# A change to a kernel

A Trainium2 kernel in raw Bass. Each change is traced through the code before it is run; then its result is given, and at the end why.

## The inputs

From the reference program:

~~~python
kernel_name = 'mk_seq_preln_d1_jaxref_r4_9ed6d1'
_drawn_inputs = setup_inputs
def setup_inputs(seed: int=0):
    np.random.seed(seed)
    _w = jnp.asarray
    def _L0_attn_setup():
        import jax, jax.numpy as jnp
        import numpy as np
        DIM = 256
        HEADS = 16
        DIM_HEAD = 64
        DIM_INNER = HEADS * DIM_HEAD
        def rms_norm(x, gamma):
            eps = 1e-12
            norm = jnp.maximum(jnp.linalg.norm(x, axis=-1, keepdims=True), eps)
            return x / norm * x.shape[-1] ** 0.5 * (gamma + 1.0)
        key = jax.random.key(seed)
        k1, k2, k3 = jax.random.split(key, 3)
        x = jax.random.normal(k1, (2, 512, DIM), dtype=jnp.float32)
        gamma = jnp.zeros((DIM,), dtype=jnp.float32)
        w_qkv = jax.random.normal(k2, (DIM, DIM_INNER * 3), dtype=jnp.float32) * DIM ** (-0.5)
        w_out = jax.random.normal(k3, (DIM_INNER, DIM), dtype=jnp.float32) * DIM_INNER ** (-0.5)
        return {'x': x, 'gamma': gamma, 'w_qkv': w_qkv, 'w_out': w_out}
    _L0_attn_in = _L0_attn_setup()
    def _L0_ffn_setup():
        import jax, jax.numpy as jnp
        import numpy as np
        NUM_EXPERTS = 8
        TOP_K = 2
        key = jax.random.key(seed)
        ks = jax.random.split(key, 4)
        B, S, H, F = (4, 1024, 256, 1024)
        x = jax.random.normal(ks[0], (B, S, H), dtype=jnp.float32)
        router_w = jax.random.normal(ks[1], (H, NUM_EXPERTS), dtype=jnp.float32) * 0.02
        w1 = jax.random.normal(ks[2], (H, F), dtype=jnp.float32) * 0.02
        b1 = jnp.zeros((F,), dtype=jnp.float32)
        w2 = jax.random.normal(ks[3], (F, H), dtype=jnp.float32) * 0.02
        b2 = jnp.zeros((H,), dtype=jnp.float32)
        return {'x': x, 'router_w': router_w, 'w1': w1, 'b1': b1, 'w2': w2, 'b2': b2}
    _L0_ffn_in = _L0_ffn_setup()
    _d = {'L0_attn_x': _L0_attn_in['x'], 'L0_attn_gamma': _L0_attn_in['gamma'], 'L0_attn_w_qkv': _L0_attn_in['w_qkv'], 'L0_attn_w_out': _L0_attn_in['w_out'], 'L0_ffn_router_w': _L0_ffn_in['router_w'], 'L0_ffn_w1': _L0_ffn_in['w1'], 'L0_ffn_b1': _L0_ffn_in['b1'], 'L0_ffn_w2': _L0_ffn_in['w2'], 'L0_ffn_b2': _L0_ffn_in['b2']}
    _x0 = _d['L0_attn_x']
    _d['L0_attn_x'] = jax.random.normal(jax.random.fold_in(jax.random.key(seed), 1), (8, 512, 256), dtype=_x0.dtype)
    del _x0
    return _d
def setup_inputs(seed=0):
    import zlib
    import numpy as np
    out = dict(_drawn_inputs(seed))
    spreads = {'L0_attn_gamma': (0.0, 0.416), 'L0_ffn_b1': (0.0, 0.1), 'L0_ffn_b2': (0.0, 0.1)}
    factors = {'L0_ffn_router_w': 8.0}
    for name, (base, spread) in spreads.items():
        noise = np.random.default_rng([zlib.crc32(name.encode()), seed]).standard_normal(out[name].shape)
        drawn = base * np.exp(spread * noise) if base else spread * noise
        out[name] = jnp.asarray(drawn.astype(out[name].dtype))
    for name, factor in factors.items():
        out[name] = (out[name] * factor).astype(out[name].dtype)
    return out
~~~

## The kernel

This version passes the check below. Parts that the changes do not touch are left out, as marked.

~~~python
from contextlib import ExitStack
import concourse.bass as bass
from concourse import mybir
F32 = mybir.dt.float32
F32R = mybir.dt.float32r
ALU = mybir.AluOpType
ACT = mybir.ActivationFunctionType
AX = mybir.AxisListType
P = 128
B, SEQ, D = 8, 512, 256
HEADS, DH = 16, 64
INNER = HEADS * DH
FF = 1024
EXPERTS = 8
TT = SEQ // P
KT = D // P
FT = FF // P
PAIRS = HEADS // 2
NPAIR = B * PAIRS
NHEAD = B * HEADS
NUNIT = 2 * NHEAD
SPB = 2 * HEADS
LN_EPS = 1e-5
RMS_EPS = 1e-12
SCALE = DH ** -0.5
FIRST_SLOT = -15
LAST_SLOT = NUNIT + 3
FFN_LN_SLOT = NUNIT - 5
PS_SCORE = (0, 2)
PS_PT = 4
PS_OUT = 6
PS_AUX = 7
PS_UP = (0, 1)
PS_XT = 2
PS_ROUTER = 4
PS_LAST_OUT = 7
PS_DOWN = (5, 6)
def plan_aux():
    plan, index = {}, {}
    def add(slot, *task):
        index[task] = len(index)
        plan.setdefault(slot, []).append((index[task], *task))
    for slot in range(FIRST_SLOT, LAST_SLOT + 1):
        b, rel = divmod(slot, SPB)
# ... lines 45 to 49 left out
            add(slot, "v", (slot + 3) // 8, rel % 8 - 5)
        if slot in (1, 2):
            add(slot, "v", 0, slot - 1)
        if rel in (25, 26) and b + 1 < B:
            add(slot, "xt", b + 1, rel - 25)
        if rel in (25, 26) and 0 <= b:
            add(slot, "out", 2 * b, rel - 25)
        if rel in (1, 2) and 0 < b:
            add(slot, "out", 2 * b - 2, rel + 1)
        if rel in (9, 10, 17, 18) and 0 < b < B:
# ... lines 60 to 63 left out
def layer_kernel(nc, x, gamma_cols, w_qkv, w_out, router_w, w1, b1_cols, w2, b2_rows, ident, out):
    aux_at, aux_index, last_out = plan_aux()
    x_v = x.rearrange("b (p t) d -> b p t d", t=TT)
    out_v = out.rearrange("b (p t) d -> b p t d", t=TT)
    x1_dram = nc.dram_tensor("x1_scratch", (B, P, TT, D), F32, kind="Internal").ap()
# ... lines 69 to 73 left out
    with ExitStack() as ctx:
        def sb(name, shape, dt, scope=ctx):
            return scope.enter_context(nc.sbuf_tensor(name, shape, dt))
        def sem(name):
            return ctx.enter_context(nc.semaphore(name))
        ps = ctx.enter_context(nc.psum_tensor("ps", [P, 8, 512], F32))
# ... lines 80 to 84 left out
        gain = sb("gain", [P, KT], F32)
        gamma_sb = sb("gamma_sb", [P, KT], F32)
        b1_sb = sb("b1_sb", [P, FT], F32)
# ... lines 88 to 101 left out
        xn = sb("xn", [P, TT, D], F32)
        xT = [sb("xT_hi", [P, KT, SEQ], F32R), sb("xT_lo", [P, KT, SEQ], F32R)]
        QL, QH, KH, KL = range(4)
        nat = sb("nat", [P, 4, SEQ], F32R)
        NPROB = 3
# ... lines 107 to 109 left out
        NSTACK = 3
# ... lines 111 to 115 left out
        NATT = 7
# ... lines 117 to 121 left out
        f_x1 = [xin[:, :, :], prob[:, 0, :].rearrange("p (t d) -> p t d", t=TT), xres[:, :, :]]
        f_x2 = xn
        f_xT = [(xT[0], nat[:, 0:2]), (xT[1], nat[:, 2:4])]
        f_h = [prob[:, 1, 0:SEQ], prob[:, 1, SEQ:2 * SEQ], prob[:, 2, 0:SEQ]]
        f_hT = [p[:, :, :, :].rearrange("p a k q -> p (a k) q") for p in pT]
# ... lines 127 to 152 left out
        s_wlo_pool = sem("weights_lo_pool")
# ... lines 154 to 156 left out
        s_pow = sem("powers_ready")
        s_xn = sem("xn_ready")
        s_score = sem("scores_done")
        s_max = sem("rowmax_done")
        s_exp = sem("exp_done")
# ... lines 162 to 166 left out
        s_pv = sem("pv_done")
# ... lines 168 to 173 left out
        s_aux = sem("aux_block_done")
        s_stack = [sem(f"head_stacked{i}") for i in range(NSTACK)]
        s_x1 = sem("x1_stored")
        s_fx1 = [sem(f"f_x1_loaded{i}") for i in range(3)]
        s_fx2 = sem("f_x2_ready")
        s_fxt = sem("f_x2_transposed")
        s_fxthi = sem("f_xT_hi")
        s_fxtlo = sem("f_xT_lo")
# ... lines 182 to 187 left out
        s_up = sem("up_done")
        s_gelu = sem("gelu_done")
        s_hhi = sem("hidden_hi")
        s_hlo = sem("hidden_lo")
        s_down = sem("down_done")
# ... lines 193 to 196 left out
        EARLY_BANKS = (7, 6, 4, 5, 7)
        def aux_bank(block_no):
            return EARLY_BANKS[block_no] if block_no < len(EARLY_BANKS) else PS_AUX
        N_CONST = 5
        N_CHUNKS = 12
        def weight_chunk(i):
            if i < 6:
                cols, k = i // 2, i % 2
                c = slice(cols * INNER, (cols + 1) * INNER)
                return wqkv_v[:, k, c], [w[:, k, c] for w in wqkv]
            if i < 8:
                c = slice((i - 6) * 4, (i - 6) * 4 + 4)
                return wout_v[:, c, :], [w[:, c, :].rearrange("p k n -> p (k n)") for w in wout]
            if i < 10:
                return w1_v[:, i - 8, :], [w[:, i - 8, :] for w in w1s]
            c = slice((i - 10) * 4, (i - 10) * 4 + 4)
            return w2_v[:, c, :], [w[:, c, :].rearrange("p k n -> p (k n)") for w in w2s]
        stage_of = [0, 1, 2, 3, 0, 1] + [3] * (N_CHUNKS - 6)
        nth_in_stage = [stage_of[:i].count(stage_of[i]) for i in range(N_CHUNKS)]
        POOL_CHUNKS = (2, 3)
        slot_of_chunks = {-8: [0, 1, 2, 3], -3: [4, 5], 12: [6], 18: [7]}
        slot_of_chunks.update({NUNIT - 6 + i: [8 + i] for i in range(4)})
        def weight_stage(i):
            return prob[:, stage_of[i], :] if stage_of[i] < NPROB else wstage[:, :]
        def wait_weight_loaded(eng, i):
            eng.wait_ge(s_wload[stage_of[i]], 16 * (nth_in_stage[i] + 1))
        def wait_weight_split(eng, i):
            if i in POOL_CHUNKS:
                eng.wait_ge(s_wlo_pool, i - POOL_CHUNKS[0] + 1)
            else:
                eng.wait_ge(s_wlo, i + 1 - sum(j < i for j in POOL_CHUNKS))
        def load_weight(sp, i):
            if nth_in_stage[i]:
                wait_weight_split(sp, max(j for j in range(i) if stage_of[j] == stage_of[i]))
            sp.dma_start(weight_stage(i), weight_chunk(i)[0]).then_inc(s_wload[stage_of[i]], 16)
        def weight_slots(slot):
            return slot_of_chunks.get(slot, [])
        def ln_task(slot):
            if slot >= FFN_LN_SLOT:
                return (B, slot - FFN_LN_SLOT) if slot - FFN_LN_SLOT < 6 else None
            b, step = divmod(slot - 17, SPB)
            return (b + 1, step) if step < 7 and 0 <= b + 1 < B else None
        def stack_loads_before(slot_of_stack, head):
            return 48 * (head // NSTACK + 1)
        @block.sync
        def _(sp):
# ... lines 243 to 254 left out
            for slot in range(FIRST_SLOT, LAST_SLOT + 1):
                b, rel = divmod(slot, SPB)
                if rel == 24 and b + 2 < B:
                    sp.wait_ge(s_xn, b + 2)
                    sp.dma_start(xin[:, :, :], x_v[b + 2]).then_inc(s_x, 16)
                if rel == 19 and 1 <= b < B:
                    sp.wait_ge(s_aux, aux_index[("out", 2 * b - 1, TT - 1)] + 1)
                    sp.dma_start(x1_dram[b - 1], xres[:, :, :]).then_inc(s_x1, 16)
                if rel == 20 and 0 <= b < B:
                    if b >= 1:
                        sp.wait_ge(s_x1, 16 * b)
                    sp.dma_start(xres[:, :, :], x_v[b]).then_inc(s_xres, 16)
                pair = (slot + 3) // 4
# ... lines 268 to 276 left out
                        sp.dma_start(dst[0:DH, 0:3, :], src[:, QH:KL + 1, :]).then_inc(s_stack[i], 16)
                        sp.dma_start(dst[DH:P, 0:1, :], src[:, QL:QL + 1, :]).then_inc(s_stack[i], 16)
                        sp.dma_start(dst[DH:P, 1:3, :], src[:, KH:KL + 1, :]).then_inc(s_stack[i], 16)
                if slot == FFN_LN_SLOT:
                    sp.wait_ge(s_xn, B)
                    sp.wait_ge(s_x1, 16)
                    sp.dma_start(f_x1[0], x1_dram[0]).then_inc(s_fx1[0], 16)
                for i in weight_slots(slot - 2):
                    if i + 1 in range(7, N_CHUNKS):
                        load_weight(sp, i + 1)
            def load_x1(c):
                sp.dma_start(f_x1[c % 3], x1_dram[c]).then_inc(s_fx1[c % 3], 16)
            def store_out(c, part):
                sp.wait_ge(s_fo, 2 * c + part + 1)
                sp.dma_start(out_v[c][:, 2 * part:2 * part + 2], f_o[:, c % 2, 2 * part:2 * part + 2])\
                    .then_inc(s_out[c % 2], 16)
            sp.wait_ge(s_pt, NUNIT)
            load_x1(1)
            sp.wait_ge(s_score, NUNIT)
# ... lines 296 to 308 left out
        def _(pe):
            def products(dst, stationary, moving, first, last):
                terms = [(0, 0), (1, 0), (0, 1)]
                for n, (i, j) in enumerate(terms):
                    ins = pe.matmul(dst, stationary[i], moving[j], start=first and n == 0,
                                    stop=last and n == len(terms) - 1)
                return ins
            def scores(n):
                head, half = divmod(n, 2)
                i = head % NSTACK
                if half == 0:
                    pe.wait_ge(s_stack[i], stack_loads_before(i, head))
                if n >= 2:
                    pe.wait_ge(s_exp, n - 1)
                for j in range(2):
                    q0 = (2 * half + j) * P
                    dst = ps[:, PS_SCORE[n % 2] + j, :]
                    pe.matmul(dst, stack[:, i, 0, q0:q0 + P], stack[:, i, 1, :], start=True, stop=False)
                    ins = pe.matmul(dst, stack[:, i, 0, q0:q0 + P], stack[:, i, 2, :], start=False, stop=True)
                ins.then_inc(s_score, 1)
            def transpose_prob(n):
                pe.wait_ge(s_prob, n + 1)
                if n >= 1:
                    pe.wait_ge(s_ptlo, n)
                for j in range(2):
                    for k in range(TT):
                        ins = pe.transpose(ps[:, PS_PT + j, k * P:(k + 1) * P],
                                           prob[:, n % NPROB, j * SEQ + k * P:j * SEQ + (k + 1) * P],
                                           identity[:, :])
                ins.then_inc(s_pt, 1)
            def weighted_values(head, part):
                quad = head // 4
                if part == 0:
                    pe.wait_ge(s_ptlo, 2 * head + 2)
                    pe.wait_ge(s_aux, aux_index[("v", quad, 1)] + 1)
                    if head >= 1:
                        pe.wait_ge(s_head, head)
                for k in range(TT):
                    ins = pe.matmul(ps[:, PS_OUT, :], vbuf[:, quad % 2, k, head % 4, :],
                                    pT[part][:, head % 2, k, :], start=part == 0 and k == 0,
                                    stop=part == 1 and k == TT - 1)
                if part == 1:
                    ins.then_inc(s_pv, 1)
            def aux(block_no, kind, *args):
                done = block_no if block_no >= len(EARLY_BANKS) else min(block_no // 2 * 2, 2)
                if done:
                    pe.wait_ge(s_aux, done)
                bank = ps[:, aux_bank(block_no), :]
                if kind == "xt":
                    b, k = args
                    pe.wait_ge(s_xn, b + 1)
                    if b == 0:
                        pe.wait_ge(s_const, 16 * N_CONST)
                    for t in range(TT):
                        ins = pe.transpose(bank[:, t * P:(t + 1) * P], xn[:, t, k * P:(k + 1) * P],
                                           identity[:, :])
                elif kind in "qk":
                    pair, = args
                    base = (kind == "k") * INNER + pair % PAIRS * P
                    wait_weight_split(pe, 1 if kind == "q" else 3)
                    if kind == "k":
                        pe.wait_ge(s_whi, 4)
                    for k in range(KT):
                        ins = products(bank, [w[:, k, base:base + P] for w in wqkv],
                                       [v[:, k, :] for v in xT], k == 0, k == KT - 1)
                elif kind == "v":
                    quad, part = args
                    base = 2 * INNER + quad % (PAIRS // 2) * 4 * DH
                    wait_weight_split(pe, 5)
                    for t in range(2):
                        c = (2 * part + t) * P
                        for k in range(KT):
                            ins = products(bank[:, t * D:(t + 1) * D], [v[:, k, c:c + P] for v in xT],
                                           [w[:, k, base:base + 4 * DH] for w in wqkv], k == 0, k == KT - 1)
                elif kind == "out":
                    half, tile = args
                    wait_weight_split(pe, 7)
                    pe.wait_ge(s_att, 4 * half + 4)
                    for j in range(4):
                        pair = 4 * half + j
                        ins = products(bank[:, 0:D],
                                       [a[:, pair % NATT, tile * P:(tile + 1) * P] for a in attT],
                                       [w[:, pair % PAIRS, :] for w in wout], j == 0, j == 3)
                ins.then_inc(s_auxfull, 1)
            def transpose_x2(c):
                pe.wait_ge(s_fx2, c + 1)
                if c == 0:
                    pe.wait_ge(s_exp, NUNIT)
                else:
                    pe.wait_ge(s_fxtlo, c)
                for k in range(KT):
                    for t in range(TT):
                        ins = pe.transpose(ps[:, PS_XT + k, t * P:(t + 1) * P],
                                           f_x2[:, t, k * P:(k + 1) * P], identity[:, :])
                ins.then_inc(s_fxt, 1)
            def route(c):
                pe.wait_ge(s_fxtlo, c + 1)
                if c >= 1:
                    pe.wait_ge(s_frs, c)
                for k in range(KT):
                    for part in range(2):
                        ins = pe.matmul(ps[0:2 * EXPERTS, PS_ROUTER, :], rw_parts[:, k, :],
                                        f_xT[part][c % 2][:, k, :], start=k == 0 and part == 0,
                                        stop=k == KT - 1 and part == 1)
                ins.then_inc(s_frm, 1)
            def transpose_logits(c):
                pe.wait_ge(s_flt, c + 1)
                for t in range(TT):
                    ins = pe.transpose(ps[:, PS_ROUTER, t * 2 * EXPERTS:(t + 1) * 2 * EXPERTS],
                                       r_logitT[:, t * P:(t + 1) * P], identity[0:2 * EXPERTS, 0:2 * EXPERTS])
                ins.then_inc(s_frt, 1)
            def up(c, f):
                n = c * FT + f
                if n >= 2:
                    pe.wait_ge(s_gelu, n - 1)
                for k in range(KT):
                    ins = products(ps[:, PS_UP[n % 2], :], [w[:, k, f * P:(f + 1) * P] for w in w1s],
                                   [v[c % 2][:, k, :] for v in f_xT], k == 0, k == KT - 1)
                ins.then_inc(s_up, 1)
            def down(c, tile):
                part, t = divmod(tile, 2)
                if c >= 1 and t == 0:
                    pe.wait_ge(s_fy, 2 * (c - 1) + part + 1)
                for f in range(FT):
                    if tile == 0:
                        pe.wait_ge(s_hlo, c * FT + f + 1)
                    ins = products(ps[:, PS_DOWN[part], t * D:(t + 1) * D],
                                   [h[:, f, tile * P:(tile + 1) * P] for h in f_hT],
                                   [w[:, f, :] for w in w2s], f == 0, f == FT - 1)
                if t == 1:
                    ins.then_inc(s_down, 1)
            for slot in range(FIRST_SLOT, LAST_SLOT + 1):
                if 0 <= slot < NUNIT:
                    scores(slot)
                for block_of_aux in aux_at.get(slot, []):
                    aux(*block_of_aux)
                if 0 <= slot - 2 < NUNIT:
                    transpose_prob(slot - 2)
                if slot == NUNIT + 1:
                    transpose_x2(0)
                if 0 <= (slot - 4) // 2 < NHEAD:
                    weighted_values(*divmod(slot - 4, 2))
            route(0)
            wait_weight_split(pe, N_CHUNKS - 1)
            for c in range(B):
                for f in range(FT):
                    up(c, f)
                    if c == 0 and f == 0:
                        transpose_logits(0)
                if c == 0:
                    for block_of_out in last_out:
                        aux(*block_of_out)
                if c + 1 < B:
                    transpose_x2(c + 1)
                down(c, 0)
                down(c, 1)
# ... lines 465 to 471 left out
        def _(act):
            def aux_hi(block_no, kind, *args):
                act.wait_ge(s_auxfull, block_no + 1)
                bank = ps[:, aux_bank(block_no), :]
                if kind == "xt":
                    ins = act.activation(xT[0][:, args[1], :], bank, ACT.Copy, scale=gain[:, args[1]:args[1] + 1])
                elif kind == "q":
                    pair, = args
                    for head in (2 * pair - 2, 2 * pair - 1):
                        if head >= 0:
                            act.wait_ge(s_stack[head % NSTACK], stack_loads_before(head % NSTACK, head))
                    ins = act.activation(nat[:, QH, :], bank, ACT.Copy, scale=SCALE)
                elif kind == "k":
# ... lines 485 to 488 left out
                                         bank.rearrange("p (t h d) -> p t h d", t=2, h=4), ACT.Copy)
                ins.then_inc(s_auxhi, 1)
            def x2_hi(c):
                act.wait_ge(s_fxt, c + 1)
                act.activation(f_xT[0][c % 2][:, :, :], ps[:, PS_XT:PS_XT + 2, :], ACT.Copy).then_inc(s_fxthi, 1)
            for slot in range(FIRST_SLOT, LAST_SLOT + 1):
                if slot == NUNIT + 2:
                    x2_hi(0)
                for i in weight_slots(slot):
                    wait_weight_loaded(act, i)
                    act.activation(weight_chunk(i)[1][0], weight_stage(i), ACT.Copy).then_inc(s_whi, 1)
                for block_of_aux in aux_at.get(slot, []):
                    if block_of_aux[1] != "out":
# ... lines 502 to 515 left out
                if 0 <= n < NUNIT:
                    act.wait_ge(s_max, n + 1)
                    if n >= NPROB:
                        act.wait_ge(s_pt, n - NPROB + 1)
                    for j in range(2):
                        ins = act.activation(prob[:, n % NPROB, j * SEQ:(j + 1) * SEQ],
                                             ps[:, PS_SCORE[n % 2] + j, :], ACT.Exp,
                                             bias=negmax[:, n % 4, j:j + 1], accum_out=rowsum[:, n % 4, j:j + 1])
                    ins.then_inc(s_exp, 1)
            def copy_logits(c):
                act.wait_ge(s_frm, c + 1)
                act.activation(r_logitT[:, :], ps[0:2 * EXPERTS, PS_ROUTER, :], ACT.Copy).then_inc(s_flt, 1)
            def router_exp(c):
                act.wait_ge(s_frs, c + 1)
                act.activation(r_exp[:, :, :], r_shift[:, :, :], ACT.Exp).then_inc(s_fre, 1)
            copy_logits(0)
            for c in range(B):
                for f in range(FT):
                    n = c * FT + f
                    act.wait_ge(s_up, n + 1)
                    if n >= 3:
                        act.wait_ge(s_hlo, n - 2)
                    act.activation(f_h[n % 3], ps[:, PS_UP[n % 2], :], ACT.Gelu_apprx_tanh,
                                   bias=b1_sb[:, f:f + 1]).then_inc(s_gelu, 1)
                if c == 0:
                    router_exp(0)
                if c + 1 < B:
# ... lines 543 to 546 left out
        def _(pool):
            pool.memset(half_pos[:, :], 0.5).then_inc(s_half, 1)
            pool.memset(half_neg[:, :], -0.5).then_inc(s_half, 1)
            pool.wait_ge(s_half, 2)
            def powers(n):
                pool.wait_ge(s_var, n + 1)
                pool.tensor_tensor(ln_std[:, :], ln_mv[:, :, 1], half_pos[:, :], ALU.pow)
                pool.tensor_tensor(ln_rstd[:, :], ln_veps[:, :], half_neg[:, :], ALU.pow).then_inc(s_pow, 1)
            def times(dst, src, scalar):
                return pool.tensor_scalar(dst, src, scalar, 1.0, ALU.mult, ALU.mult)
            for slot in range(FIRST_SLOT, LAST_SLOT + 2):
                n = slot - 1
                if 0 <= n < NUNIT:
                    pool.wait_ge(s_inv, n + 1)
                    for j in range(2):
                        p = prob[:, n % NPROB, j * SEQ:(j + 1) * SEQ]
# ... lines 563 to 567 left out
                for i in weight_slots(slot):
                    if i in POOL_CHUNKS:
                        pool.wait_ge(s_whi, i + 1)
                        hi_part, lo_part = weight_chunk(i)[1]
                        pool.tensor_tensor(lo_part, weight_stage(i), hi_part, ALU.subtract).then_inc(s_wlo_pool, 1)
                pair, r = divmod(slot - 8, 4)
                if r == 0 and 0 <= pair < NPAIR:
                    pool.wait_ge(s_head, 2 * pair + 2)
                    if pair >= NATT:
                        pool.wait_ge(s_aux, aux_index[("out", (pair - NATT) // 4, TT - 1)] + 1)
                    pool.tensor_scalar(attT[0][:, pair % NATT, :], att32[:, :], 1.0, 1.0, ALU.mult, ALU.mult)\
                        .then_inc(s_atthi, 1)
                    pool.wait_ge(s_atthi, pair + 1)
                    pool.tensor_tensor(attT[1][:, pair % NATT, :], att32[:, :], attT[0][:, pair % NATT, :],
                                       ALU.subtract).then_inc(s_att, 1)
            for c in range(B):
                for f in range(FT):
                    n = c * FT + f
                    pool.wait_ge(s_gelu, n + 1)
                    if c >= 1 and f == 0:
                        pool.wait_ge(s_down, 2 * c)
                    pool.tensor_scalar(f_hT[0][:, f, :], f_h[n % 3], 1.0, 1.0, ALU.mult, ALU.mult)\
                        .then_inc(s_hhi, 1)
                    if c == 0 and f == 4:
                        powers(B + 1)
                if c + 2 < B:
                    powers(B + c + 2)
        @block.vector
        def _(dve):
            chain = [0]
            def link(ins):
                chain[0] += 1
                ins.then_inc(s_dve, 1)
                dve.wait_ge(s_dve, chain[0])
            def statistics_step(src, t, last):
                link(dve.bn_stats(ln_stats[:, t, :], src))
                link(dve.bn_aggr(ln_mv[:, t, :], ln_stats[:, t, :]))
                if last:
                    dve.tensor_scalar(ln_veps[:, :], ln_mv[:, :, 1], LN_EPS, None, ALU.add).then_inc(s_var, 1)
            def attention_scale():
                root = float(D) ** 0.5
                link(dve.scalar_tensor_tensor(ln_norm[:, 0, :], ln_std[:, :], root, ln_rstd[:, :],
                                              ALU.mult, ALU.mult))
                link(dve.tensor_scalar(ln_norm[:, 1, :], ln_norm[:, 0, :], RMS_EPS, None, ALU.max))
                link(dve.reciprocal(ln_norm[:, 2, :], ln_norm[:, 1, :]))
                link(dve.scalar_tensor_tensor(ln_scale[:, :], ln_rstd[:, :], root, ln_norm[:, 2, :],
                                              ALU.mult, ALU.mult))
            def normalise(dst, src, t, scale):
                return dve.tensor_scalar(dst, src, ln_mv[:, t, 0:1], scale[:, t:t + 1], ALU.subtract, ALU.mult)
            def lo(dst, full, hi, scale=None):
                if scale is None:
                    return dve.tensor_tensor(dst, full, hi, ALU.subtract)
                return dve.scalar_tensor_tensor(dst, full, scale, hi, ALU.mult, ALU.subtract)
            def aux_done(block_no, kind, *args):
                bank = ps[:, aux_bank(block_no), :]
                if kind == "out":
                    half, tile = args
                    dve.wait_ge(s_auxfull, block_no + 1)
                    if half % 2 == 0:
                        dve.wait_ge(s_xres, 16 * (half // 2 + 1))
                    else:
                        dve.wait_ge(s_aux, aux_index[("out", half - 1, tile)] + 1)
                    dve.tensor_tensor(xres[:, tile, :], bank[:, 0:D], xres[:, tile, :], ALU.add)\
                        .then_inc(s_aux, 1)
                    return
                hi_no = sum(1 for k in range(block_no + 1) if aux_kind[k] != "out")
                dve.wait_ge(s_auxhi, hi_no)
                if kind == "xt":
                    k = args[1]
                    ins = lo(xT[1][:, k, :], bank, xT[0][:, k, :], gain[:, k:k + 1])
                elif kind == "q":
                    ins = lo(nat[:, QL, :], bank, nat[:, QH, :], SCALE)
                elif kind == "k":
                    ins = lo(nat[:, KL, :], bank, nat[:, KH, :])
                else:
                    quad, part = args
                    v = vbuf[:, quad % 2, 2 * part:2 * part + 2, :, :]
                    ins = lo(v[:, :, :, DH:2 * DH], bank.rearrange("p (t h d) -> p t h d", t=2, h=4),
                             v[:, :, :, 0:DH])
                ins.then_inc(s_aux, 1)
            aux_kind = [task[0] for task in aux_index]
            def ffn_stats(c, t):
                if t == 0:
                    dve.wait_ge(s_fx1[c % 3], 16 * (c // 3 + 1))
                statistics_step(f_x1[c % 3][:, t, :], t, t == TT - 1)
            def ffn_normalise(c):
                dve.wait_ge(s_pow, B + c + 1)
                if c >= 1:
                    dve.wait_ge(s_fxt, c)
                for t in range(TT):
                    ins = normalise(f_x2[:, t, :], f_x1[c % 3][:, t, :], t, ln_rstd)
                ins.then_inc(s_fx2, 1)
            def ffn_split(c):
                dve.wait_ge(s_fxthi, c + 1)
                lo(f_xT[1][c % 2][:, :, :], ps[:, PS_XT:PS_XT + 2, :], f_xT[0][c % 2][:, :, :]).then_inc(s_fxtlo, 1)
            for slot in range(FIRST_SLOT, LAST_SLOT + 1):
                n = slot
                if 0 <= n < NUNIT:
                    dve.wait_ge(s_score, n + 1)
# ... lines 667 to 669 left out
                if 0 <= n < NUNIT:
                    dve.wait_ge(s_exp, n + 1)
                    dve.reciprocal(rowinv[:, n % 4, :], rowsum[:, n % 4, :]).then_inc(s_inv, 1)
                for block_of_aux in aux_at.get(slot, []):
                    aux_done(*block_of_aux)
                n = slot - 2
                if 0 <= n < NUNIT:
# ... lines 677 to 679 left out
                        "p k (j q) -> p j k q", j=2) for p in pT]
                    lo(part[1], ps[:, PS_PT:PS_PT + 2, :].rearrange("p j (k q) -> p j k q", k=TT),
                       part[0]).then_inc(s_ptlo, 1)
                if slot == NUNIT + 2:
                    ffn_split(0)
                head, part = divmod(slot - 4, 2)
                if part == 1 and 0 <= head < NHEAD:
                    dve.wait_ge(s_vlo, head + 1)
                    if head >= 2 and head % 2 == 0:
                        dve.wait_ge(s_att, head // 2)
                    dve.tensor_tensor(att32[head % 2 * DH:(head % 2 + 1) * DH, :], ps[0:DH, PS_OUT, :],
                                      vlo_part[:, :], ALU.add).then_inc(s_head, 1)
                if slot == -9:
                    dve.wait_ge(s_const, 16 * N_CONST)
                    dve.tensor_scalar(gain[:, :], gamma_sb[:, :], 1.0, None, ALU.add)
                    link(dve.tensor_copy(rw_parts[:, :, 0:EXPERTS], rw_sb[:, :, :]))
# ... lines 696 to 703 left out
                if task:
# ... lines 705 to 714 left out
                    elif step == 5:
                        dve.wait_ge(s_pow, b + 1)
                        attention_scale()
                    elif step == 6:
                        for t in range(TT):
                            ins = normalise(xn[:, t, :], xb[:, t, :], t, ln_scale)
                        ins.then_inc(s_xn, 1)
            def routing_shift(c):
                dve.wait_ge(s_frt, c + 1)
                logits = ps[:, PS_ROUTER, 0:TT * 2 * EXPERTS].rearrange("p (t e) -> p t e", t=TT)
                link(dve.tensor_copy(r_half[:, :, :], logits[:, :, EXPERTS:]))
                link(dve.tensor_tensor(r_logit[:, :, :], logits[:, :, 0:EXPERTS], r_half[:, :, :], ALU.add))
                link(dve.tensor_reduce(r_max[:, :], r_logit[:, :, :], AX.X, ALU.max))
                dve.tensor_tensor(r_shift[:, :, :], r_logit[:, :, :],
                                  r_max[:, :].unsqueeze(2).broadcast_to((P, TT, EXPERTS)),
                                  ALU.subtract).then_inc(s_frs, 1)
# ... lines 731 to 758 left out
                                                   f_x1[c % 3][:, tile, :], ALU.mult, ALU.add)
                ins.then_inc(s_fo, 1)
            for c in range(B):
                for f in range(FT):
                    n = c * FT + f
                    dve.wait_ge(s_hhi, n + 1)
                    lo(f_hT[1][:, f, :], f_h[n % 3], f_hT[0][:, f, :]).then_inc(s_hlo, 1)
                    if c == 0 and f == 0:
                        routing_shift(0)
                    if c == 0 and 1 <= f <= TT:
                        ffn_stats(1, f - 1)
                    if c == 0 and f == 6:
                        ffn_normalise(1)
                if c == 0:
                    for block_of_out in last_out:
                        aux_done(*block_of_out)
# ... lines 775 to 786 left out
def kernel(**inputs):
# ... lines 788 to 790 left out
    get = lambda name: np.asarray(inputs[name])
# ... lines 792 to 805 left out
    args = [nc.dram_tensor(k, v.shape, mybir.dt.from_np(v.dtype), kind="ExternalInput").ap()
            for k, v in arrays.items()]
    out = nc.dram_tensor("out_y", (B, SEQ, D), F32, kind="ExternalOutput").ap()
# ... lines 809 to 812 left out
~~~

## The check

Each version is built for the chip and then run in the instruction-level simulator with its race detector on. The run must end, and the outputs must be finite and agree with the reference within bounds. A version can fail by a data race, a semaphore race, a deadlock, NaN or inf, wrong values, a read of memory that it has not written, or a refusal by the build. The simulator fills memory that was never written with NaN and refuses most reads of bytes that still belong to an earlier tile.

## Change 1, to the kernel above

~~~diff
--- before.py
+++ after.py
@@ -25,7 +25,8 @@
 SCALE = DH ** -0.5
 FIRST_SLOT = -15
 LAST_SLOT = NUNIT + 3
-FFN_LN_SLOT = NUNIT - 5
+UP_SLOT = NUNIT
+TAIL_UPS = 4
 PS_SCORE = (0, 2)
 PS_PT = 4
 PS_OUT = 6
@@ -50,7 +51,7 @@
             add(slot, "v", (slot + 3) // 8, rel % 8 - 5)
         if slot in (1, 2):
             add(slot, "v", 0, slot - 1)
-        if rel in (25, 26) and b + 1 < B:
+        if rel in (25, 26) and 0 <= b + 1 <= B:
             add(slot, "xt", b + 1, rel - 25)
         if rel in (25, 26) and 0 <= b:
             add(slot, "out", 2 * b, rel - 25)
@@ -213,16 +214,17 @@
             return w2_v[:, c, :], [w[:, c, :].rearrange("p k n -> p (k n)") for w in w2s]
         stage_of = [0, 1, 2, 3, 0, 1] + [3] * (N_CHUNKS - 6)
         nth_in_stage = [stage_of[:i].count(stage_of[i]) for i in range(N_CHUNKS)]
-        POOL_CHUNKS = (2, 3)
+        POOL_CHUNKS = (2, 3, 8, 9, 10, 11)
         slot_of_chunks = {-8: [0, 1, 2, 3], -3: [4, 5], 12: [6], 18: [7]}
-        slot_of_chunks.update({NUNIT - 6 + i: [8 + i] for i in range(4)})
+        slot_of_chunks.update({NUNIT - 7: [8], NUNIT - 6: [9], NUNIT - 4: [10], NUNIT - 2: [11]})
+        HIDDEN_SLOTS = [UP_SLOT + 2, UP_SLOT + 3]
         def weight_stage(i):
             return prob[:, stage_of[i], :] if stage_of[i] < NPROB else wstage[:, :]
         def wait_weight_loaded(eng, i):
             eng.wait_ge(s_wload[stage_of[i]], 16 * (nth_in_stage[i] + 1))
         def wait_weight_split(eng, i):
             if i in POOL_CHUNKS:
-                eng.wait_ge(s_wlo_pool, i - POOL_CHUNKS[0] + 1)
+                eng.wait_ge(s_wlo_pool, POOL_CHUNKS.index(i) + 1)
             else:
                 eng.wait_ge(s_wlo, i + 1 - sum(j < i for j in POOL_CHUNKS))
         def load_weight(sp, i):
@@ -232,10 +234,12 @@
         def weight_slots(slot):
             return slot_of_chunks.get(slot, [])
         def ln_task(slot):
-            if slot >= FFN_LN_SLOT:
-                return (B, slot - FFN_LN_SLOT) if slot - FFN_LN_SLOT < 6 else None
             b, step = divmod(slot - 17, SPB)
-            return (b + 1, step) if step < 7 and 0 <= b + 1 < B else None
+            return (b + 1, step) if step < 7 and 0 <= b + 1 <= B else None
+        def aux_of(slot):
+            blocks = aux_at.get(slot, [])
+            cut = len(blocks) if slot < 0 else 1
+            return blocks[:cut], blocks[cut:]
         def stack_loads_before(slot_of_stack, head):
             return 48 * (head // NSTACK + 1)
         @block.sync
@@ -257,6 +261,10 @@
                 if rel == 24 and b + 2 < B:
                     sp.wait_ge(s_xn, b + 2)
                     sp.dma_start(xin[:, :, :], x_v[b + 2]).then_inc(s_x, 16)
+                if rel == 24 and b + 2 == B:
+                    sp.wait_ge(s_xn, B)
+                    sp.wait_ge(s_x1, 16)
+                    sp.dma_start(f_x1[0], x1_dram[0]).then_inc(s_fx1[0], 16)
                 if rel == 19 and 1 <= b < B:
                     sp.wait_ge(s_aux, aux_index[("out", 2 * b - 1, TT - 1)] + 1)
                     sp.dma_start(x1_dram[b - 1], xres[:, :, :]).then_inc(s_x1, 16)
@@ -277,12 +285,8 @@
                         sp.dma_start(dst[0:DH, 0:3, :], src[:, QH:KL + 1, :]).then_inc(s_stack[i], 16)
                         sp.dma_start(dst[DH:P, 0:1, :], src[:, QL:QL + 1, :]).then_inc(s_stack[i], 16)
                         sp.dma_start(dst[DH:P, 1:3, :], src[:, KH:KL + 1, :]).then_inc(s_stack[i], 16)
-                if slot == FFN_LN_SLOT:
-                    sp.wait_ge(s_xn, B)
-                    sp.wait_ge(s_x1, 16)
-                    sp.dma_start(f_x1[0], x1_dram[0]).then_inc(s_fx1[0], 16)
-                for i in weight_slots(slot - 2):
-                    if i + 1 in range(7, N_CHUNKS):
+                for i in weight_slots(slot - 1):
+                    if 6 < i + 1 < N_CHUNKS:
                         load_weight(sp, i + 1)
             def load_x1(c):
                 sp.dma_start(f_x1[c % 3], x1_dram[c]).then_inc(s_fx1[c % 3], 16)
@@ -356,7 +360,10 @@
                 bank = ps[:, aux_bank(block_no), :]
                 if kind == "xt":
                     b, k = args
-                    pe.wait_ge(s_xn, b + 1)
+                    if b < B:
+                        pe.wait_ge(s_xn, b + 1)
+                    else:
+                        pe.wait_ge(s_fx2, 1)
                     if b == 0:
                         pe.wait_ge(s_const, 16 * N_CONST)
                     for t in range(TT):
@@ -390,19 +397,22 @@
                                        [a[:, pair % NATT, tile * P:(tile + 1) * P] for a in attT],
                                        [w[:, pair % PAIRS, :] for w in wout], j == 0, j == 3)
                 ins.then_inc(s_auxfull, 1)
+            def wait_x2_split(c):
+                if c == 0:
+                    pe.wait_ge(s_aux, aux_index[("xt", B, KT - 1)] + 1)
+                else:
+                    pe.wait_ge(s_fxtlo, c)
             def transpose_x2(c):
                 pe.wait_ge(s_fx2, c + 1)
-                if c == 0:
-                    pe.wait_ge(s_exp, NUNIT)
-                else:
-                    pe.wait_ge(s_fxtlo, c)
+                if c >= 2:
+                    pe.wait_ge(s_fxtlo, c - 1)
                 for k in range(KT):
                     for t in range(TT):
                         ins = pe.transpose(ps[:, PS_XT + k, t * P:(t + 1) * P],
                                            f_x2[:, t, k * P:(k + 1) * P], identity[:, :])
                 ins.then_inc(s_fxt, 1)
             def route(c):
-                pe.wait_ge(s_fxtlo, c + 1)
+                wait_x2_split(c)
                 if c >= 1:
                     pe.wait_ge(s_frs, c)
                 for k in range(KT):
@@ -419,6 +429,10 @@
                 ins.then_inc(s_frt, 1)
             def up(c, f):
                 n = c * FT + f
+                if n == 0:
+                    wait_x2_split(0)
+                    wait_weight_split(pe, 9)
+                    pe.wait_ge(s_exp, NUNIT)
                 if n >= 2:
                     pe.wait_ge(s_gelu, n - 1)
                 for k in range(KT):
@@ -440,24 +454,27 @@
             for slot in range(FIRST_SLOT, LAST_SLOT + 1):
                 if 0 <= slot < NUNIT:
                     scores(slot)
-                for block_of_aux in aux_at.get(slot, []):
+                early, late = aux_of(slot)
+                for block_of_aux in early:
                     aux(*block_of_aux)
                 if 0 <= slot - 2 < NUNIT:
                     transpose_prob(slot - 2)
-                if slot == NUNIT + 1:
-                    transpose_x2(0)
                 if 0 <= (slot - 4) // 2 < NHEAD:
                     weighted_values(*divmod(slot - 4, 2))
+                for block_of_aux in late:
+                    aux(*block_of_aux)
+                if 0 <= slot - UP_SLOT < TAIL_UPS:
+                    up(0, slot - UP_SLOT)
             route(0)
-            wait_weight_split(pe, N_CHUNKS - 1)
             for c in range(B):
-                for f in range(FT):
+                for f in range(TAIL_UPS if c == 0 else 0, FT):
                     up(c, f)
-                    if c == 0 and f == 0:
+                    if c == 0 and f == TAIL_UPS:
                         transpose_logits(0)
                 if c == 0:
                     for block_of_out in last_out:
                         aux(*block_of_out)
+                    wait_weight_split(pe, N_CHUNKS - 1)
                 if c + 1 < B:
                     transpose_x2(c + 1)
                 down(c, 0)
@@ -474,7 +491,9 @@
                 act.wait_ge(s_auxfull, block_no + 1)
                 bank = ps[:, aux_bank(block_no), :]
                 if kind == "xt":
-                    ins = act.activation(xT[0][:, args[1], :], bank, ACT.Copy, scale=gain[:, args[1]:args[1] + 1])
+                    b, k = args
+                    scale = gain[:, k:k + 1] if b < B else 1.0
+                    ins = act.activation(xT[0][:, k, :], bank, ACT.Copy, scale=scale)
                 elif kind == "q":
                     pair, = args
                     for head in (2 * pair - 2, 2 * pair - 1):
@@ -489,11 +508,15 @@
                                          bank.rearrange("p (t h d) -> p t h d", t=2, h=4), ACT.Copy)
                 ins.then_inc(s_auxhi, 1)
             def x2_hi(c):
-                act.wait_ge(s_fxt, c + 1)
+                act.wait_ge(s_fxt, c)
                 act.activation(f_xT[0][c % 2][:, :, :], ps[:, PS_XT:PS_XT + 2, :], ACT.Copy).then_inc(s_fxthi, 1)
+            def gelu(n):
+                act.wait_ge(s_up, n + 1)
+                if n >= 3:
+                    act.wait_ge(s_hlo, n - 2)
+                act.activation(f_h[n % 3], ps[:, PS_UP[n % 2], :], ACT.Gelu_apprx_tanh,
+                               bias=b1_sb[:, n % FT:n % FT + 1]).then_inc(s_gelu, 1)
             for slot in range(FIRST_SLOT, LAST_SLOT + 1):
-                if slot == NUNIT + 2:
-                    x2_hi(0)
                 for i in weight_slots(slot):
                     wait_weight_loaded(act, i)
                     act.activation(weight_chunk(i)[1][0], weight_stage(i), ACT.Copy).then_inc(s_whi, 1)
@@ -522,6 +545,8 @@
                                              ps[:, PS_SCORE[n % 2] + j, :], ACT.Exp,
                                              bias=negmax[:, n % 4, j:j + 1], accum_out=rowsum[:, n % 4, j:j + 1])
                     ins.then_inc(s_exp, 1)
+                if 0 <= slot - UP_SLOT < TAIL_UPS:
+                    gelu(slot - UP_SLOT)
             def copy_logits(c):
                 act.wait_ge(s_frm, c + 1)
                 act.activation(r_logitT[:, :], ps[0:2 * EXPERTS, PS_ROUTER, :], ACT.Copy).then_inc(s_flt, 1)
@@ -530,13 +555,8 @@
                 act.activation(r_exp[:, :, :], r_shift[:, :, :], ACT.Exp).then_inc(s_fre, 1)
             copy_logits(0)
             for c in range(B):
-                for f in range(FT):
-                    n = c * FT + f
-                    act.wait_ge(s_up, n + 1)
-                    if n >= 3:
-                        act.wait_ge(s_hlo, n - 2)
-                    act.activation(f_h[n % 3], ps[:, PS_UP[n % 2], :], ACT.Gelu_apprx_tanh,
-                                   bias=b1_sb[:, f:f + 1]).then_inc(s_gelu, 1)
+                for f in range(TAIL_UPS if c == 0 else 0, FT):
+                    gelu(c * FT + f)
                 if c == 0:
                     router_exp(0)
                 if c + 1 < B:
@@ -554,6 +574,15 @@
                 pool.tensor_tensor(ln_rstd[:, :], ln_veps[:, :], half_neg[:, :], ALU.pow).then_inc(s_pow, 1)
             def times(dst, src, scalar):
                 return pool.tensor_scalar(dst, src, scalar, 1.0, ALU.mult, ALU.mult)
+            def hidden_hi(n):
+                c, f = divmod(n, FT)
+                pool.wait_ge(s_gelu, n + 1)
+                if c == 0 and f in (0, TT):
+                    pool.wait_ge(s_pv, NHEAD - 1 + f // TT)
+                if c >= 1 and f == 0:
+                    pool.wait_ge(s_down, 2 * c)
+                pool.tensor_scalar(f_hT[0][:, f, :], f_h[n % 3], 1.0, 1.0, ALU.mult, ALU.mult)\
+                    .then_inc(s_hhi, 1)
             for slot in range(FIRST_SLOT, LAST_SLOT + 2):
                 n = slot - 1
                 if 0 <= n < NUNIT:
@@ -570,6 +599,8 @@
                         pool.wait_ge(s_whi, i + 1)
                         hi_part, lo_part = weight_chunk(i)[1]
                         pool.tensor_tensor(lo_part, weight_stage(i), hi_part, ALU.subtract).then_inc(s_wlo_pool, 1)
+                if slot in HIDDEN_SLOTS:
+                    hidden_hi(HIDDEN_SLOTS.index(slot))
                 pair, r = divmod(slot - 8, 4)
                 if r == 0 and 0 <= pair < NPAIR:
                     pool.wait_ge(s_head, 2 * pair + 2)
@@ -581,14 +612,9 @@
                     pool.tensor_tensor(attT[1][:, pair % NATT, :], att32[:, :], attT[0][:, pair % NATT, :],
                                        ALU.subtract).then_inc(s_att, 1)
             for c in range(B):
-                for f in range(FT):
-                    n = c * FT + f
-                    pool.wait_ge(s_gelu, n + 1)
-                    if c >= 1 and f == 0:
-                        pool.wait_ge(s_down, 2 * c)
-                    pool.tensor_scalar(f_hT[0][:, f, :], f_h[n % 3], 1.0, 1.0, ALU.mult, ALU.mult)\
-                        .then_inc(s_hhi, 1)
-                    if c == 0 and f == 4:
+                for f in range(len(HIDDEN_SLOTS) if c == 0 else 0, FT):
+                    hidden_hi(c * FT + f)
+                    if c == 0 and f == FT - 2:
                         powers(B + 1)
                 if c + 2 < B:
                     powers(B + c + 2)
@@ -634,7 +660,8 @@
                 dve.wait_ge(s_auxhi, hi_no)
                 if kind == "xt":
                     k = args[1]
-                    ins = lo(xT[1][:, k, :], bank, xT[0][:, k, :], gain[:, k:k + 1])
+                    scale = gain[:, k:k + 1] if args[0] < B else None
+                    ins = lo(xT[1][:, k, :], bank, xT[0][:, k, :], scale)
                 elif kind == "q":
                     ins = lo(nat[:, QL, :], bank, nat[:, QH, :], SCALE)
                 elif kind == "k":
@@ -652,14 +679,17 @@
                 statistics_step(f_x1[c % 3][:, t, :], t, t == TT - 1)
             def ffn_normalise(c):
                 dve.wait_ge(s_pow, B + c + 1)
-                if c >= 1:
-                    dve.wait_ge(s_fxt, c)
+                if c >= 2:
+                    dve.wait_ge(s_fxt, c - 1)
                 for t in range(TT):
                     ins = normalise(f_x2[:, t, :], f_x1[c % 3][:, t, :], t, ln_rstd)
                 ins.then_inc(s_fx2, 1)
             def ffn_split(c):
-                dve.wait_ge(s_fxthi, c + 1)
+                dve.wait_ge(s_fxthi, c)
                 lo(f_xT[1][c % 2][:, :, :], ps[:, PS_XT:PS_XT + 2, :], f_xT[0][c % 2][:, :, :]).then_inc(s_fxtlo, 1)
+            def hidden_lo(n):
+                dve.wait_ge(s_hhi, n + 1)
+                lo(f_hT[1][:, n % FT, :], f_h[n % 3], f_hT[0][:, n % FT, :]).then_inc(s_hlo, 1)
             for slot in range(FIRST_SLOT, LAST_SLOT + 1):
                 n = slot
                 if 0 <= n < NUNIT:
@@ -670,7 +700,8 @@
                 if 0 <= n < NUNIT:
                     dve.wait_ge(s_exp, n + 1)
                     dve.reciprocal(rowinv[:, n % 4, :], rowsum[:, n % 4, :]).then_inc(s_inv, 1)
-                for block_of_aux in aux_at.get(slot, []):
+                early, late = aux_of(slot)
+                for block_of_aux in early:
                     aux_done(*block_of_aux)
                 n = slot - 2
                 if 0 <= n < NUNIT:
@@ -680,8 +711,6 @@
                         "p k (j q) -> p j k q", j=2) for p in pT]
                     lo(part[1], ps[:, PS_PT:PS_PT + 2, :].rearrange("p j (k q) -> p j k q", k=TT),
                        part[0]).then_inc(s_ptlo, 1)
-                if slot == NUNIT + 2:
-                    ffn_split(0)
                 head, part = divmod(slot - 4, 2)
                 if part == 1 and 0 <= head < NHEAD:
                     dve.wait_ge(s_vlo, head + 1)
@@ -689,6 +718,10 @@
                         dve.wait_ge(s_att, head // 2)
                     dve.tensor_tensor(att32[head % 2 * DH:(head % 2 + 1) * DH, :], ps[0:DH, PS_OUT, :],
                                       vlo_part[:, :], ALU.add).then_inc(s_head, 1)
+                for block_of_aux in late:
+                    aux_done(*block_of_aux)
+                if slot in HIDDEN_SLOTS:
+                    hidden_lo(HIDDEN_SLOTS.index(slot))
                 if slot == -9:
                     dve.wait_ge(s_const, 16 * N_CONST)
                     dve.tensor_scalar(gain[:, :], gamma_sb[:, :], 1.0, None, ALU.add)
@@ -759,16 +792,15 @@
                                                    f_x1[c % 3][:, tile, :], ALU.mult, ALU.add)
                 ins.then_inc(s_fo, 1)
             for c in range(B):
-                for f in range(FT):
-                    n = c * FT + f
-                    dve.wait_ge(s_hhi, n + 1)
-                    lo(f_hT[1][:, f, :], f_h[n % 3], f_hT[0][:, f, :]).then_inc(s_hlo, 1)
-                    if c == 0 and f == 0:
+                first = len(HIDDEN_SLOTS) if c == 0 else 0
+                for f in range(first, FT):
+                    hidden_lo(c * FT + f)
+                    if c == 0 and f - first < TT:
+                        ffn_stats(1, f - first)
+                    if c == 0 and f == first + 1:
                         routing_shift(0)
-                    if c == 0 and 1 <= f <= TT:
-                        ffn_stats(1, f - 1)
-                    if c == 0 and f == 6:
-                        ffn_normalise(1)
+                if c == 0:
+                    ffn_normalise(1)
                 if c == 0:
                     for block_of_out in last_out:
                         aux_done(*block_of_out)
~~~

### Trace

1. The diff in order.
 - Constants: `FFN_LN_SLOT` goes; `UP_SLOT` = 256, `TAIL_UPS` = 4.
 - `plan_aux`: "xt" also for b = B, at slots 249 and 250.
 - Weights: chunks 8 to 11 are split by Pool, at slots 249, 250, 252, 254; SP loads one slot sooner.
 - `ln_task` gives b = 8 at slots 241 to 247; `aux_of` splits a slot's blocks into early and late.
 - SP: x1[0] goes into `xin` at slot 216.
 - PE: chunk 0's x2 transposes become aux blocks; s_fxt/s_fxthi/s_fxtlo counts shift by one; four `up` calls move into slots 256 to 259; late blocks follow `weighted_values`.
 - ACT: scale 1.0 for b = B; `gelu` in slots 256 to 259.
 - Pool/DVE: `hidden_hi`, `hidden_lo` at slots 258 and 259; chunk 1's stats, `routing_shift` and normalise move.

2. Layer-norm of chunk 0. SP at slot 216 (b = 6, rel 24) waits s_xn 8. Batch 7's step 6 is at 17+32·6+6 = 215, so `xin` has been consumed. s_x1 ≥ 16 comes from the store at slot 51. DVE steps for b = 8 run at 241 to 247. The dispatch for b == B (lines 705-714) is left out; it formerly saw steps 0 to 5 and now also sees 6. The printed lines do not decide what it does at 6. The Pool line calling `powers` is also left out.

3. Is `f_x2` (= xn) overwritten while being read? Batch 7's transposes are at slots 217 and 218; DVE's `aux_done` for them waits s_auxhi, hence s_auxfull, before slot 246. Ordered. For c = 1, DVE has passed `aux_done` of xt(8,1) at slot 250. For c = 2, `wait_ge(s_fxt, 1)` is transpose_x2(1), the first increment now. The renumbering agrees throughout: `x2_hi(1)` waits 1, `ffn_split(1)` waits 1, `route(1)` waits s_fxtlo 1.

4. xT reuse by xt(8,k). ACT writes xT[0] and DVE xT[1], exactly `f_xT[part][0]`. Do q/k/v of batch 7 still read xT? The last v is quad 31, at 245 and 246. The q/k lines are left out; the aux order and s_auxfull cover any q/k with a lower block number, and pair 63's scores start at slot 252 after its stack load. Ordinary batches have the same spacing before xt at rel 25, so those blocks precede 249. The operands are legal: Copy with immediate 1.0, and a `tensor_tensor` with one PSUM input, as the page on PSUM in the Trainium skill permits for VectorE.

5. Early/late order and deadlock. At 249, xt is early and out is late. PE: xt, transpose_prob(247), weighted_values, out. transpose_prob(247) needs s_prob 248 (Pool slot 248) and s_ptlo 247 (DVE slot 248): earlier slots. weighted_values head h at slot 2h+4 needs ptlo from DVE slot 2h+3 and s_head from slot 2h+3. So a late PE block never awaits this slot's later DVE work. Pool's att wait: pair 7 at slot 36 needs out(0,3) from slot 34; pair 11 at slot 52 needs out(1,3) from slot 50. No ring here.

6. Weight chain. SP loads 8 at slot 19, after s_wlo 8−2 = 6. Slot 249: ACT hi 8, s_whi 9; Pool waits 9, writes lo, s_wlo_pool 3 (index 2). SP slot 250 loads 9 after 3; ACT slot 250 hi; Pool 4. SP 251 loads 10, ACT 252; Pool 5. SP 253 loads 11, ACT 254; Pool 6. Each step depends on an earlier one. The one `wstage` is refilled only after the lo split, which itself follows hi. Whether w1s shares bytes with other weights is in left-out lines.

7. First `up`. Slot 256: waits s_aux for xt(8,1), chunk 9 (s_wlo_pool 4) and s_exp 256. Banks 0 and 1 were scores of 254; exp follows rowmax, so both readers have finished. Bank 2/3 readers end with exp 255, covering transpose_x2(1). exp 255 needs s_pt 253, transpose_prob(252), PE slot 254. Closed.

8. `gelu(0)` writes prob[:,1,0:512] on ACT. Does 253 (253 mod 3 = 1) still need it? transpose_prob(253) is PE slot 255 and (254) is slot 256, both before up(0,0). The TensorE page of the Trainium skill says matmuls complete in program order, and a transpose is a matmul, so s_up 1 covers both reads. prob 2 (unit 254) for gelu(2) is covered likewise. prob 0 is refilled by load_x1(1) only after s_pt 256.

9. Hidden writes into pT. f 0..3 lie in a = 0, the even heads; f 4..7 in a = 1. `hidden_hi(0)` waits s_pv 127, so head 126 is finished (PE slot 257); head 127 uses a = 1, and f = 4 waits s_pv 128. DVE's lo writes wait s_hhi and inherit this.

10. Tail ring. gelu(3), ACT slot 259, waits s_hlo 1: DVE 258, s_hhi 1, Pool 258, s_gelu 1 (ACT 256), s_up 1 (PE 256). up(2) waits gelu 1, up(3) gelu 2. Pool 259 `hidden_hi(1)` needs gelu 2; Pool 260 att 63 needs s_head 128, DVE 259, which needs head 127's pv from PE 259, before up(3). Does PE 259 depend on ACT 259? Only on gelu 2, from 257. No ring.

11. After the slots. route(0) uses bank 4, freed by s_ptlo 256 in weighted_values(127,0). up(0,4) waits gelu 3, then transpose_logits waits copy_logits, which ACT issues before gelu(4). DVE: f = 2..5 do stats(1, 0..3), so s_var reaches 10; routing_shift at f = 3 awaits transposes issued after up(0,4), which need no later DVE work. Pool: hidden_hi(6), powers(9) waits s_var 10, given at DVE f = 5, which needs only hhi 6. Then hidden_hi(7), hidden_lo(7), ffn_normalise(1) with s_pow 10. last_out follows on PE and DVE alike; half 15 needs s_att 64 from Pool 260. down follows s_wlo_pool 6.

12. Weighing. No race, ring or bad operand appears. The riskiest new access is gelu(0) into prob while the attention tail runs, closed by s_up 1 behind the transposes on PE; next is hidden_hi into pT, closed by s_pv 127 and 128. What remains is unseen code, chiefly step 6 of b = B. The forecast is a pass.

Verdict before the run: it passes the check (chance of passing: 85 in 100).

### Result

The version failed with a data race.

~~~text
RaceCondition: Single-core race (core 0)
WRITE(xn) without proper synchronization with prior op WRITE(xn) which is DVE instruction #1276, but this WRITE is only synchronized with DVE instructions through #1275.
Prior Instruction I-17146 : DVE TensorScalarPtr wait:S[powers_ready]>=9 out=[dt.float32@xn_set:[[1024, 128], [1, 256]]] in=[dt.float32@xin_set:[[1024, 128], [1, 256]], dt.float32@ln_mv_set:[[8, 128], [1, 1]], dt.float32@ln_rstd_set:[[4, 128], [1, 1]]] op0=AluOpType.subtract reverse0=False op1=AluOpType.mult reverse1=False apply_transpose=False is_tensor_scalar_addr=False is_scalar_tensor_tensor=False is_tensor_tensor_scan=False negate_second_output=False 
Current Instruction I-17160 : DVE TensorScalarPtr out=[dt.float32@xn_set:[[1024, 128], [1, 256]]] in=[dt.float32@xin_set:[[1024, 128], [1, 256]], dt.float32@ln_mv_set:[[8, 128], [1, 1]], dt.float32@ln_scale_set:[[4, 128], [1, 1]]] op0=AluOpType.subtract reverse0=False op1=AluOpType.mult reverse1=False apply_transpose=False is_tensor_scalar_addr=False is_scalar_tensor_tensor=False is_tensor_tensor_scan=False negate_second_output=False 
~~~

## Trying a fix

The message reports two DVE writes of `xn`. The prior one, I-17146 (DVE #1276), waits `powers_ready` >= 9 and scales by `ln_rstd`: `ffn_normalise(0)`, which fills `f_x2`, the same buffer. The current one, I-17160, is synchronized only through #1275 and scales by `ln_scale`: the attention normalise at `elif step == 6`. The old FFN branch of `ln_task` gave b = B only steps 0 to 5. The changed return uses `step < 7` for b = B too. At slot 247, `divmod(230, 32)` is (7, 6), so the task is (8, 6). The left-out dispatch likely normalises chunk 0 at step 5, and step 6 then overwrites x2 and adds a ninth `s_xn`. A repair must stop b = B after step 5. Limiting `ln_task` does that for every caller; another wait would leave wrong values.

~~~diff
--- before.py
+++ after.py
@@ -236,5 +236,5 @@
         def ln_task(slot):
             b, step = divmod(slot - 17, SPB)
-            return (b + 1, step) if step < 7 and 0 <= b + 1 <= B else None
+            return (b + 1, step) if step < (6 if b + 1 == B else 7) and 0 <= b + 1 <= B else None
         def aux_of(slot):
             blocks = aux_at.get(slot, [])
~~~

Slot 247 now yields no task, so `xn` keeps the output of `ffn_normalise(0)` until the transposes at 249 and 250, and `s_xn` ends at 8, the largest count any printed wait needs. Steps 0 to 5 for b = B are those the old kernel ran, only earlier. No count or space is added. The remaining risk is a second fault in slots 249 to 260 that the first one hid: weight buffers that share bytes, or the moved `up` calls. Chance of passing: 85 in 100.

The patched version passed the check.

The pass bears out that removing task (8, 6) is enough: the second write to `xn` is gone and x2 reaches the transposes. This is a cure; it adds no wait and gives up none of the change. The patched version was not run on a chip. That step 5 normalises chunk 0 was a guess at left-out lines; the run fits it but does not show those lines.

## Why change 1 failed

The message supplies the rule: a DVE write must be synchronised with an earlier DVE write of the same bytes. Before the change, `slot - FFN_LN_SLOT < 6` kept b = B out of `elif step == 6:`. A chip would likely be harmed too (not run): `pe.wait_ge(s_fx2, 1)` and `pe.wait_ge(s_aux, done)` do not keep the overwrite behind PE's transposes, so they could read rows with the wrong scale.

The trace in hindsight. Step 2 stopped short. It noticed that b = 8 "now also sees 6", then wrote that "The printed lines do not decide what it does at 6." That is so, since a left-out arm above could have taken the task, but the printed arm `elif step == 6:` has no test on b, writes xn and increments s_xn. The message shows that the task reached it. The old range for b = B ended at step 5, so any left-out arm for chunk 0 had to finish its work by then. The question needed following to the writes of the one arm in view.

Step 3 asked whether `f_x2` is overwritten while being read, but tested only the writes of `ffn_normalise` for chunks 0, 1 and 2 against the transposes before them. It took `ffn_normalise(0)` for xn's last writer before slots 249 and 250. Listing the writers of xn (`f_x2 = xn`) from slot 241 on would have found the second. Its "Ordered" was therefore false for the pair that matters. Step 12 named step 6 as the chief thing unseen, yet wrote that no race appears and forecast a pass.

The weight counts, the s_fxt renumbering and the tail order in steps 3 and 6 to 11 hold, and the patched version passed with them unchanged.

To carry over. When a special case of a step scheduler is folded into the general range, list each (batch, step) pair that is newly produced and run the printed arm it falls into, checking which aliased buffer it writes.
